# A change to a kernel

A Trainium2 kernel in raw Bass. Each change is traced through the code before it is run; then its result is given, and at the end why.

## The inputs

From the reference program:

~~~python
kernel_name = 'mk_hybrid_d1_jaxref_r8_50ffb7'
~~~

The reference program's inputs, by name, type and shape:

~~~text
L0_attn_a_x: float32 [16, 256, 128]
L0_attn_a_Wq: float32 [128, 128]
L0_attn_a_Wk: float32 [128, 128]
L0_attn_a_Wv: float32 [128, 128]
L0_attn_a_Wo: float32 [128, 128]
L0_attn_a_bo: float32 [128]
L0_attn_a_rel_emb: float32 [32, 16]
L0_attn_b_Wq: float32 [128, 1024]
L0_attn_b_Wkv: float32 [128, 2048]
L0_attn_b_Wout: float32 [1024, 128]
L0_attn_b_bout: float32 [128]
L0_ffn_gate_w: float32 [16, 128]
L0_ffn_Wg: float32 [16, 256, 128]
L0_ffn_Wu: float32 [16, 256, 128]
L0_ffn_Wd: float32 [16, 128, 256]
L0_ffn_Ws_g: float32 [256, 128]
L0_ffn_Ws_u: float32 [256, 128]
L0_ffn_Ws_d: float32 [128, 256]
~~~

## The kernel

This version passes the check below. Parts that the changes do not touch are left out, as marked.

~~~python
import math
from contextlib import ExitStack, contextmanager
import numpy as np
import concourse.bass as bass
from concourse import mybir
F32 = mybir.dt.float32
F32R = mybir.dt.float32r
BF16 = mybir.dt.bfloat16
ALU = mybir.AluOpType
ACT = mybir.ActivationFunctionType
AX = mybir.AxisListType
NB = 16
N = 256
D = 128
# ... lines 15 to 19 left out
def semaphores(nc, tag, names):
    held = {n: nc.alloc_semaphore(tag + n) for n in names.split()}
# ... lines 22 to 24 left out
def need(eng, sem, value):
    if isinstance(value, int) and value <= 0:
        return
    eng.wait_ge(sem, value)
def values(eng, *terms):
    return [t if isinstance(t, int) else eng.snap(t) for t in terms]
def stats_tiles(nc, dve, chain, x, b, stat, mv, gate):
# ... lines 32 to 35 left out
    for half in range(NH):
        last = nc.vector.bn_aggr(mv[:, half, :], stat[:, half, :])
    return last
def rstd_tiles(nc, pool, mv, consts, rstd, added, count):
    two = lambda c: consts[:, c:c + 1].broadcast_to([128, NH])
    nc.gpsimd.tensor_tensor(rstd[:, 0, :], mv[:, :, 1], two(0), ALU.add).then_inc(added, 1)
    pool.wait_ge(added, count)
    return nc.gpsimd.tensor_tensor(rstd[:, 1, :], rstd[:, 0, :], two(1), ALU.pow)
def norm_tiles(nc, x, b, mv, rstd, xn):
    for half in range(NH):
        last = nc.vector.tensor_scalar(xn[:, half, :], x[:, 2 * b + half, :], mv[:, half, 0:1],
                                       rstd[:, 1, half:half + 1], ALU.subtract, ALU.mult)
    return last
class Chain:
# ... lines 50 to 54 left out
    def reach(self, n=None):
        self.eng.wait_ge(self.sem, self.base + (self.n if n is None else n))
    def close(self):
        assert self.n == self.links, (self.n, self.links)
def causal_attention(nc, ctx, x, ident, x_in, wq, wk, wv, wo, bo, rel_emb, buckets):
    H, DH = 16, 8
    GROUPS, GH = 4, 4
    SCALE = DH ** -0.5
    LT, LP, LN_ = 2, 4, 6
# ... lines 64 to 66 left out
    def sb(name, shape, dt=F32):
        return ctx.enter_context(nc.sbuf_tensor("a_" + name, shape, dt))
    def bank(name):
        return ctx.enter_context(nc.psum_tensor("a_" + name, [128, 512], F32))
# ... lines 71 to 77 left out
    stat, mv, rstd = sb("stat", [128, NH, 6]), sb("mv", [128, NH, 2]), sb("rstd", [128, 2, NH])
    gate, gate2, consts = sb("gate", [128, 1]), sb("gate2", [1, 1]), sb("consts", [128, 2])
    xn = sb("xn", [128, NH, D])
# ... lines 81 to 96 left out
    S, PT = [bank("S0"), bank("S1")], [bank("PT0"), bank("PT1")]
    OT, ON, QK, M = bank("OT"), bank("ON"), bank("QK"), bank("M")
    names = ("w_loaded rel_loaded hot_loaded x0_loaded x_loaded bo_loaded w_split dist_done dist_copied dist_stored "
             "bias_loaded v_cleared prep mv veps rstd sc mx ex tr ptv pta ot ots on o of ofs wo x_done xn_r xt xth xtl qk q1 rs q2 q3 kept "
             "packed v vs xb msk norm")
# ... lines 102 to 119 left out
    def _(sp):
        for n, w in enumerate((wq, wk, wv, wo)):
            sp.dma_start(w_in[:, n, :], w).then_inc(s["w_loaded"], 16)
# ... lines 123 to 135 left out
        def pack(b, par):
            for p, ready in ((0, "q1"), (1, "q2"), (2, "q3")):
                sp.wait_ge(s[ready], b + 1)
# ... lines 139 to 147 left out
        def iteration(b, par, attend, prep):
            if prep:
# ... lines 150 to 152 left out
    def _(pool):
# ... lines 154 to 162 left out
        def prep_r(b):
            pool.wait_ge(s["mv"], b + 1)
            rstd_tiles(nc, pool, mv, consts, rstd, s["veps"], b + 1).then_inc(s["rstd"], 1)
        def prep(b):
# ... lines 167 to 169 left out
            nc.gpsimd.tensor_tensor(part[2][:, :], rest[:, :], part[1][:, :], ALU.subtract).then_inc(s["q3"], 1)
            pool.wait_ge(s["bo_loaded"], 16)
            pool.wait_ge(s["xn_r"], b + 1)
            nc.gpsimd.tensor_tensor(x[:, bass.ds(2 * b, 2), :], x[:, bass.ds(2 * b, 2), :],
                                    bo_all[:, :].rearrange("p (a d) -> p a d", a=1).broadcast_to([128, NH, D]),
                                    ALU.add).then_inc(s["xb"], 1)
        prep_r(0)
        prep(0)
        def iteration(b, par, attend, pr):
            if pr:
                prep_r(b + 1)
                prep(b + 1)
        stepper(pool, iteration)
    @blk.tensor
    def _(pe):
# ... lines 185 to 188 left out
        def transpose_x(b):
# ... lines 190 to 193 left out
            for half in range(NH):
                last = nc.tensor.transpose(M[:, 128 * half:128 * half + 128], xn[:, half, :], ident[:, :])
            last.then_inc(s["xt"], 1)
        def project(b):
            pe.wait_ge(s["w_split"], 2)
            pe.wait_ge(s["xtl"], b + 1)
            need(pe, s["rs"], b)
            for side in range(2):
                out = QK[:, N * side:N * side + N]
                nc.tensor.matmul(out, w_hi[:, side, :], xt_hi[:, :], start=True, stop=False)
                nc.tensor.matmul(out, w_hi[:, side, :], xt_lo[:, :], start=False, stop=False)
                last = nc.tensor.matmul(out, w_lo[:, side, :], xt_hi[:, :], start=False, stop=True)
            last.then_inc(s["qk"], 1)
            for half in range(NH):
                out, cols = M[:, D * half:D * half + D], slice(128 * half, 128 * half + 128)
                nc.tensor.matmul(out, xt_hi[:, cols], w_hi[:, 2, :], start=True, stop=False)
                nc.tensor.matmul(out, xt_lo[:, cols], w_hi[:, 2, :], start=False, stop=False)
                last = nc.tensor.matmul(out, xt_hi[:, cols], w_lo[:, 2, :], start=False, stop=True)
            last.then_inc(s["v"], 1)
        def scores(b, par, h):
            if h == 0:
                pe.wait_ge(s["packed"], 16 * NDMA * (b + 1))
            need(pe, s["mx"], H * b + h - 1)
            q, k = qk_pack[0][par][:, h, :], qk_pack[1][par][:, h, :]
            nc.tensor.matmul(S[h % 2][:, 0:128], q[:, 0:128], k[:, 0:128], start=True, stop=True)
            nc.tensor.matmul(S[h % 2][:, 128:384], q[:, 128:256], k[:, :], start=True, stop=True).then_inc(s["sc"], 1)
# ... lines 220 to 235 left out
        def attend_v(b, par, j):
            pe.wait_ge(s["pta"], N_EV_ACT * b + j + 1)
            pe.wait_ge(s["ptv"], (H - N_EV_ACT) * b + 3 * j + 3)
            if j == 0:
                pe.wait_ge(s["vs"], b + 1)
            need(pe, s["ots"], GROUPS * b + j)
            for kt, cols, src in ((0, slice(0, 256), slice(0, 256)), (1, slice(128, 256), slice(256, 384))):
# ... lines 243 to 254 left out
        def turn_back(b, free_of):
            pe.wait_ge(s["o"], GROUPS * (b + 1))
            need(pe, s["vs"], free_of)
# ... lines 258 to 267 left out
        project(0)
        def iteration(b, par, attend, prep):
            for step in range(H if attend else 12):
                if attend:
                    scores(b, par, step)
                n, h = lagged(b, step, LT)
                if real(n) and (attend or step < LT):
# ... lines 275 to 281 left out
                if step == 3 and prep:
                    transpose_x(b + 1)
                if step == 5 and prep:
                    project(b + 1)
                if step == 9 and real(b - 1):
                    turn_back(b - 1, b + 2 if prep else 0)
# ... lines 288 to 291 left out
    def _(act):
        def prep_a(b):
            act.wait_ge(s["xt"], b + 1)
            need(act, s["v"], b)
            nc.scalar.copy(xt_hi[:, :], M[:, 0:N]).then_inc(s["xth"], 1)
        def prep_b(b):
            act.wait_ge(s["qk"], b + 1)
            need(act, s["kept"], 96 * b)
            nc.scalar.copy(part[0][:, :], QK[:, :]).then_inc(s["q1"], 1)
        def prep_c(b, par):
# ... lines 302 to 305 left out
            nc.scalar.copy(v_pad[par][:, :, :, 0:DH],
                           M[:, 0:NH * D].rearrange("p (t h r) -> p t h r", t=NH, r=DH)).then_inc(s["vs"], 1)
        def prep_d(b):
            act.wait_ge(s["rs"], b + 1)
            nc.scalar.copy(part[1][:, :], rest[:, :]).then_inc(s["q2"], 1)
        def exps(b, h):
            act.wait_ge(s["mx"], H * b + h + 1)
            nc.scalar.activation(prob[h % 4][:, 0:128], prob[h % 4][:, 0:128], ACT.Exp, bias=shift[:, h % 4, 0:1], scale=-1.0)
            nc.scalar.activation(prob[h % 4][:, 128:384], prob[h % 4][:, 128:384], ACT.Exp, bias=shift[:, h % 4, 1:2],
                                 scale=-1.0).then_inc(s["ex"], 1)
        def copy_p(b, h):
# ... lines 317 to 321 left out
            nc.scalar.copy(prob_t[h % 8][:, :], PT[h % 2][:, 0:384]).then_inc(s["pta"], 1)
        def copy_o(b, j):
            act.wait_ge(s["ot"], GROUPS * b + j + 1)
            need(act, s["on"], GROUPS * b + j)
            nc.scalar.copy(o_t[:, :], OT[:, 0:N]).then_inc(s["ots"], 1)
# ... lines 327 to 330 left out
        def iteration(b, par, attend, prep):
            for step in range(H if attend else 12):
                if attend:
                    exps(b, step)
                n, h = lagged(b, step, LT)
                if ev_act(h) and real(n) and (attend or step < LT):
# ... lines 337 to 340 left out
                if prep:
# ... lines 342 to 349 left out
                if step == 9 and real(b - 1):
                    act.wait_ge(s["of"], b)
                    nc.scalar.copy(of_t[:, :], M[:, 0:N]).then_inc(s["ofs"], 1)
        stepper(act, iteration)
    @blk.vector
    def _(dve):
        dve.wait_ge(s["w_loaded"], 64)
        nc.vector.tensor_copy(w_hi[:, :, :], w_in[:, 0:3, :]).then_inc(s["w_split"], 1)
        dve.wait_ge(s["w_split"], 1)
        nc.vector.tensor_tensor(w_lo[:, :, :], w_in[:, 0:3, :], w_hi[:, :, :].bitcast(F32), ALU.subtract).then_inc(s["w_split"], 1)
# ... lines 360 to 362 left out
        def prep_a(b):
            chain = Chain(dve, s["prep"], 3, b)
            need(dve, s["xb"], b)
            stats_tiles(nc, dve, chain, x, b, stat, mv, gate).then_inc(s["mv"], 1)
            chain.close()
        def prep_n(b):
            dve.wait_ge(s["rstd"], b + 1)
            need(dve, s["xt"], b)
            norm_tiles(nc, x, b, mv, rstd, xn).then_inc(s["xn_r"], 1)
        def prep_b(b):
            dve.wait_ge(s["xth"], b + 1)
            nc.vector.tensor_tensor(xt_lo[:, :], M[:, 0:N], xt_hi[:, :].bitcast(F32), ALU.subtract).then_inc(s["xtl"], 1)
        def prep_c(b):
            dve.wait_ge(s["q1"], b + 1)
            need(dve, s["q3"], b)
            nc.vector.tensor_tensor(rest[:, :], QK[:, :], part[0][:, :], ALU.subtract).then_inc(s["rs"], 1)
        def copy_and_bias(b, h, cb, ch, attend, copy):
            if attend:
                dve.wait_ge(s["sc"], H * b + h + 1)
                need(dve, s["tr"], H * b + h - 3)
            if copy:
# ... lines 384 to 391 left out
            if attend:
                nc.vector.tensor_tensor_reduce(out=prob[h % 4][:, 0:128], in0=S[h % 2][:, 0:128], in1=bias[:, h, 128:256],
                                               scale=-SCALE, scalar=BIG, op0=ALU.add, op1=ALU.min,
                                               accum_out=shift[:, h % 4, 0:1])
                nc.vector.tensor_tensor_reduce(out=prob[h % 4][:, 128:384], in0=S[h % 2][:, 128:384], in1=bias[:, h, :],
                                               scale=-SCALE, scalar=BIG, op0=ALU.add, op1=ALU.min,
                                               accum_out=shift[:, h % 4, 1:2]).then_inc(s["mx"], 1)
        def normalise(b, j):
            dve.wait_ge(s["on"], GROUPS * b + j + 1)
            turned = ON[:, 0:NH * 128].rearrange("p (t g r) -> p t g r", t=NH, g=GH)
            nc.vector.reciprocal(r_sum[:, :, :], turned[:, :, :, DH]).then_inc(s["norm"], 1)
# ... lines 403 to 405 left out
            nc.vector.tensor_tensor(
                o[:, :, GH * DH * j:GH * DH * (j + 1)].rearrange("p t (g r) -> p t g r", g=GH), turned[:, :, :, 0:DH],
# ... lines 408 to 415 left out
        def iteration(b, par, attend, prep):
            for step in range(H if attend else 12):
                n, h = lagged(b, step, LT)
                copy_and_bias(b, step, n, h, attend, not ev_act(h) and real(n) and (attend or step < LT))
# ... lines 420 to 422 left out
                if prep:
# ... lines 424 to 431 left out
                if step == 11 and real(b - 1):
                    dve.wait_ge(s["wo"], b)
                    dve.wait_ge(s["xb"], b)
                    tiles = bass.ds(2 * (b - 1), 2)
                    nc.vector.tensor_tensor(x[:, tiles, :], x[:, tiles, :], M[:, 0:N].rearrange("p (t d) -> p t d", t=NH),
                                            ALU.add).then_inc(s["x_done"], 1)
# ... lines 438 to 446 left out
def within(b, count):
    return not isinstance(b, int) or 0 <= b < count
def expert_choice_ffn(nc, tag, x, ident, gate_w, wg, wu, wd, ws_g, ws_u, ws_d, slots):
    E, F, CAP = 16, 256, 32
# ... lines 451 to 455 left out
    NG = NB // BG
    with ExitStack() as ctx:
        def sb(name, shape, dt=F32):
            return ctx.enter_context(nc.sbuf_tensor(tag + name, shape, dt))
# ... lines 460 to 469 left out
        with ExitStack() as mid:
            eo_all = mid.enter_context(nc.sbuf_tensor(tag + "eo_all", [128, NB, NJ, D], F32))
            with ExitStack() as sub:
                xg_hi = sub.enter_context(nc.sbuf_tensor(tag + "xg_hi", [128, E, NB, CAP], F32R))
# ... lines 474 to 480 left out
def normalise_and_share(nc, tag, ctx, x, ident, gate_w, ws_g, ws_u, ws_d, slots, logits, xn_all, slot, E, F, FT, CAP):
    sb = lambda name, shape, dt=F32: ctx.enter_context(nc.sbuf_tensor(tag + name, shape, dt))
    bank = lambda name: ctx.enter_context(nc.psum_tensor(tag + name, [128, 512], F32))
    C = 2 * F + E
# ... lines 485 to 487 left out
    stat, mv, rstd = sb("stat", [128, NH, 6]), sb("mv", [128, 2, NH, 2]), sb("rstd", [128, 2, 2, NH])
    xn = [sb(f"xn{u}", [128, NH, D]) for u in range(2)]
# ... lines 490 to 494 left out
    L, Y = bank("L"), bank("Y")
    names = "w_loaded d_loaded split ready mv veps rstd prep xn kept xt xth xtl gu lg lgc gel hid y xadd"
# ... lines 497 to 500 left out
    def _(sp):
        for src, at in ((ws_g, 0), (ws_u, F), (gate_w, 2 * F)):
            sp.dma_start(w_in[:, at:at + src.shape[1]], src).then_inc(s["w_loaded"], 16)
# ... lines 504 to 506 left out
    def _(pool):
        nc.gpsimd.memset(consts[:, 0:1], EPS)
        nc.gpsimd.memset(consts[:, 1:2], -0.5).then_inc(s["ready"], 1)
        pool.wait_ge(s["ready"], 1)
        def iteration(it, par):
            if within(it, NB):
                pool.wait_ge(s["mv"], it + 1)
                need(pool, s["xn"], it - 1)
                rstd_tiles(nc, pool, mv[:, par], consts, rstd[:, par], s["veps"], it + 1).then_inc(s["rstd"], 1)
            b = it - 1
            if within(b, NB):
                pool.wait_ge(s["xn"], b + 1)
                nc.gpsimd.tensor_copy(xn_all[:, bass.ds(2 * b, NH), :], xn[1 - par][:, :, :]).then_inc(s["kept"], 1)
# ... lines 520 to 522 left out
    def _(dve):
        dve.wait_ge(s["w_loaded"], 48)
        dve.wait_ge(s["split"], 1)
        nc.vector.tensor_tensor(w_lo[:, :], w_in[:, :], w_hi[:, :].bitcast(F32), ALU.subtract).then_inc(s["split"], 1)
        def iteration(it, par):
            b = it - 2
            if within(b, NB):
                dve.wait_ge(s["xth"], b + 1)
                need(dve, s["lg"], b - 1)
                nc.vector.tensor_tensor(xt_lo[par][:, :], XT[par][:, 0:N], xt_hi[par][:, :].bitcast(F32),
                                        ALU.subtract).then_inc(s["xtl"], 1)
            b = it - 4
            if within(b, NB):
                dve.wait_ge(s["y"], b + 1)
                nc.vector.tensor_tensor(x[:, bass.ds(2 * b, NH), :], x[:, bass.ds(2 * b, NH), :],
                                        Y[:, 0:N].rearrange("p (t d) -> p t d", t=NH), ALU.add).then_inc(s["xadd"], 1)
            b = it - 3
            if within(b, NB):
# ... lines 541 to 545 left out
            if within(b, NB):
                dve.wait_ge(s["rstd"], b + 1)
                need(dve, s["xt"], b - 1)
                need(dve, s["kept"], b - 1)
                norm_tiles(nc, x, b, mv[:, 1 - par], rstd[:, 1 - par], xn[1 - par]).then_inc(s["xn"], 1)
            if within(it, NB):
                chain = Chain(dve, s["prep"], 3, it)
                stats_tiles(nc, dve, chain, x, it, stat, mv[:, par], gate).then_inc(s["mv"], 1)
# ... lines 554 to 556 left out
    def _(act):
        act.wait_ge(s["w_loaded"], 48)
        nc.scalar.copy(w_hi[:, :], w_in[:, :]).then_inc(s["split"], 1)
        def iteration(it, par):
            b = it - 1
            if within(b, NB):
                act.wait_ge(s["xt"], b + 1)
                need(act, s["lg"], b - 1)
                nc.scalar.copy(xt_hi[1 - par][:, :], XT[1 - par][:, 0:N]).then_inc(s["xth"], 1)
            b = it - 2
            if within(b, NB):
# ... lines 568 to 572 left out
                nc.scalar.copy(logits[:, :, bass.ds(b, 1), :].rearrange("p t a e -> p t (a e)"),
# ... lines 574 to 576 left out
    def _(pe):
        pe.wait_ge(s["d_loaded"], 32)
        pe.wait_ge(s["split"], 2)
        def iteration(it, par):
            b = it - 1
            if within(b, NB):
                pe.wait_ge(s["xn"], b + 1)
                need(pe, s["xtl"], b - 1)
                for half in range(NH):
                    last = nc.tensor.transpose(XT[1 - par][:, 128 * half:128 * half + 128], xn[1 - par][:, half, :],
                                               ident[:, :])
                last.then_inc(s["xt"], 1)
            b = it - 2
            if within(b, NB):
                pe.wait_ge(s["xtl"], b + 1)
                need(pe, s["hid"], b - 1)
                for bank_, at in ((G[par], 0), (U[par], F)):
                    for t in range(FT):
                        out, cols = bank_[:, N * t:N * t + N], slice(at + 128 * t, at + 128 * t + 128)
# ... lines 596 to 600 left out
                for half in range(NH):
                    out, rows, cols = L[:, E * half:E * half + E], slice(128 * half, 128 * half + 128), slice(2 * F, C)
                    nc.tensor.matmul(out, xt_hi[par][:, rows], w_hi[:, cols], start=True, stop=False)
                    nc.tensor.matmul(out, xt_lo[par][:, rows], w_hi[:, cols], start=False, stop=False)
                    last = nc.tensor.matmul(out, xt_hi[par][:, rows], w_lo[:, cols], start=False, stop=True)
                last.then_inc(s["lg"], 1)
            b = it - 3
            if within(b, NB):
# ... lines 609 to 616 left out
def route(nc, tag, ctx, ident, logits, weight, place, E, CAP, BG, NG):
    sb = lambda name, shape, dt=F32: ctx.enter_context(nc.sbuf_tensor(tag + name, shape, dt))
# ... lines 619 to 623 left out
    W = [ctx.enter_context(nc.psum_tensor(tag + f"W{g}", [128, 512], F32)) for g in range(NG)]
    P = [ctx.enter_context(nc.psum_tensor(tag + f"P{g}", [128, 512], F32)) for g in range(NG)]
    s = ctx.enter_context(semaphores(nc, tag, "low exped link weighed turned back"))
# ... lines 627 to 634 left out
    def _(pe):
        pe.wait_ge(s["weighed"], 1)
        for g in range(NG):
            for half in range(NH):
                tiles = weight[:, half, BG * g:BG * (g + 1), :].rearrange("p b e -> p (b e)")
                last = nc.tensor.transpose(W[g][:, 128 * half:128 * half + 128], tiles, ident[:, :])
            last.then_inc(s["turned"], 1)
        for g in range(NG):
# ... lines 643 to 646 left out
            last.then_inc(s["turned"], 1)
    @blk.vector
    def _(dve):
# ... lines 650 to 655 left out
        nc.vector.tensor_tensor(low[:, :, :], flat(logits), over(top[:, :]), ALU.subtract).then_inc(s["low"], 1)
        nc.vector.memset(ones[:, :], 1.0)
        dve.wait_ge(s["exped"], 1)
        link(nc.vector.tensor_reduce(total[:, 0, :], low[:, :, :], AX.X, ALU.add))
        link(nc.vector.reciprocal(total[:, 1, :], total[:, 0, :]))
        nc.vector.tensor_tensor(flat(weight), low[:, :, :], over(total[:, 1, :]), ALU.mult).then_inc(s["weighed"], 1)
        for g in range(NG):
            dve.wait_ge(s["turned"], g + 1)
            last = nc.vector.tensor_copy(left[0][:, g, :], W[g][:, 0:N])
# ... lines 665 to 673 left out
        for g in range(NG):
            last = nc.vector.tensor_tensor_scan(count[:, g, :], ones[:, :], chosen[:, g, :], 0.0, ALU.mult, ALU.add)
# ... lines 676 to 678 left out
        for g in range(NG):
            dve.wait_ge(s["turned"], NG + g + 1)
# ... lines 681 to 687 left out
def gather(nc, tag, ctx, xn_all, place, slot, xg_hi, xg_lo, E, CAP):
    sb = lambda name, shape, dt=F32: ctx.enter_context(nc.sbuf_tensor(tag + name, shape, dt))
    bank = lambda name: ctx.enter_context(nc.psum_tensor(tag + name, [128, 512], F32))
# ... lines 691 to 694 left out
    s = ctx.enter_context(semaphores(nc, tag, "hi lo hot got outh outl"))
# ... lines 696 to 698 left out
    def _(pool):
        def iteration(it, par):
            if within(it, NB):
                pool.wait_ge(s["hi"], it + 1)
                need(pool, s["got"], it - 1)
                nc.gpsimd.tensor_tensor(xs_lo[par][:, :, :], xn_all[:, bass.ds(2 * it, NH), :],
                                        xs_hi[par][:, :, :].bitcast(F32), ALU.subtract).then_inc(s["lo"], 1)
        pipelined(pool, iteration, NB, DEPTH, LEAD)
    @blk.scalar
    def _(act):
        def iteration(it, par):
            if within(it, NB):
                need(act, s["got"], it - 1)
                nc.scalar.copy(xs_hi[par][:, :, :], xn_all[:, bass.ds(2 * it, NH), :]).then_inc(s["hi"], 1)
            b = it - 1
            if within(b, NB):
                act.wait_ge(s["got"], b + 1)
                nc.scalar.copy(xg_hi[:, :, bass.ds(b, 1), :].rearrange("p e a c -> p e (a c)"),
# ... lines 717 to 719 left out
    def _(dve):
        def iteration(it, par):
            if within(it, NB):
# ... lines 723 to 727 left out
            if within(b, NB):
# ... lines 729 to 733 left out
    def _(pe):
        def iteration(it, par):
            if within(it, NB):
# ... lines 737 to 746 left out
def experts(nc, tag, ctx, xg_hi, xg_lo, wg, wu, wd, eo_all, E, F, FT, CAP):
    S = NB * CAP
    ST = S // 128
    UNROLL = 4
    sb = lambda name, shape, dt=F32: ctx.enter_context(nc.sbuf_tensor(tag + name, shape, dt))
    bank = lambda name: ctx.enter_context(nc.psum_tensor(tag + name, [128, 512], F32))
# ... lines 753 to 756 left out
    act_g = sb("act_g", [128, FT, S])
    hid = [sb(f"hid{u}", [128, FT, S]) for u in range(2)]
# ... lines 759 to 806 left out
    def _(act):
        def iteration(e, u, i):
            if within(e, E):
                act.wait_ge(s[f"w_in{u % 2}"], 32 * half_count(e, u, i))
                need(act, s["gu"], FT * (e - 1))
                nc.scalar.copy(w_hi[u % 2][:, :, :], w_in[u % 2][:, :, :]).then_inc(s["w_hi"], 1)
            e, u = e - 1, (u - 1) % UNROLL
            if within(e, E):
# ... lines 815 to 820 left out
    def _(pool):
        def iteration(e, u, i):
            if within(e, E):
                pool.wait_ge(s["w_hi"], e + 1)
                nc.gpsimd.tensor_tensor(w_lo[u % 2][:, :, :], w_in[u % 2][:, :, :], w_hi[u % 2][:, :, :].bitcast(F32),
                                        ALU.subtract).then_inc(s["w_lo"], 1)
# ... lines 827 to 847 left out
    def _(pe):
# ... lines 849 to 857 left out
        def iteration(e, u, i):
            if within(e, E):
                pe.wait_ge(s["w_lo"], e + 1)
                hi = xg_hi[:, bass.ds(e, 1), :, :].rearrange("p a b c -> p (a b c)")
                lo = xg_lo[:, bass.ds(e, 1), :, :].rearrange("p a b c -> p (a b c)")
                for t in range(FT):
                    need(pe, s["hid"], FT * (e - 1) + t + 1)
                    for k, bank_ in enumerate((G[t], U[t])):
                        cols = slice(128 * t, 128 * t + 128)
                        nc.tensor.matmul(bank_[:, :], w_hi[u % 2][:, k, cols], hi, start=True, stop=False)
                        nc.tensor.matmul(bank_[:, :], w_hi[u % 2][:, k, cols], lo, start=False, stop=False)
                        last = nc.tensor.matmul(bank_[:, :], w_lo[u % 2][:, k, cols], hi, start=False, stop=True)
# ... lines 870 to 873 left out
def combine(nc, tag, ctx, x, ident, place, weight, slot, eo_all, E, CAP, NJ):
    sb = lambda name, shape, dt=F32: ctx.enter_context(nc.sbuf_tensor(tag + name, shape, dt))
    bank = lambda name: ctx.enter_context(nc.psum_tensor(tag + name, [128, 512], F32))
# ... lines 877 to 885 left out
    def _(pool):
        def iteration(it, par):
            if within(it, NB):
# ... lines 889 to 894 left out
    def _(dve):
        def iteration(it, par):
            if within(it, NB):
# ... lines 898 to 902 left out
            if within(b, NB):
# ... lines 904 to 907 left out
            if within(b, NB):
                dve.wait_ge(s["y"], b + 1)
                nc.vector.tensor_tensor(x[:, bass.ds(2 * b, NH), :], x[:, bass.ds(2 * b, NH), :],
                                        Y[par][:, 0:N].rearrange("p (t d) -> p t d", t=NH), ALU.add).then_inc(s["xadd"], 1)
        pipelined(dve, iteration, NB, DEPTH, LEAD)
    @blk.scalar
    def _(act):
        def iteration(it, par):
            b = it - 1
            if within(b, NB):
                act.wait_ge(s["t0"], b + 1)
                need(act, s["y"], b - 1)
                nc.scalar.copy(mix_t[1 - par][:, 0:2, :], T[1 - par][0][:, :].rearrange("p (j s) -> p j s", j=2)).then_inc(s["ta"], 1)
        pipelined(act, iteration, NB, DEPTH, LEAD)
    @blk.tensor
    def _(pe):
        def iteration(it, par):
            if within(it, NB):
# ... lines 926 to 932 left out
                                T[par][k][:, at:at + 128],
                                mix[par][:, half, 4 * j:4 * j + 4, :].rearrange("p e c -> p (e c)"), ident[:, :])
                    last.then_inc(s[signal], 1)
            b = it - 1
            if within(b, NB):
                pe.wait_ge(s["ta"], b + 1)
                pe.wait_ge(s["tv"], b + 1)
                need(pe, s["xadd"], b - 1)
                for half in range(NH):
                    for j in range(NJ):
                        rows = eo_all[:, bass.ds(b, 1), j, :].rearrange("p a d -> p (a d)")
                        last = nc.tensor.matmul(Y[1 - par][:, D * half:D * half + D],
                                                mix_t[1 - par][:, j, 128 * half:128 * half + 128], rows,
                                                start=(j == 0), stop=(j == NJ - 1))
                last.then_inc(s["y"], 1)
        pipelined(pe, iteration, NB, DEPTH, LEAD)
def rotary_attention(nc, ctx, x, ident, wqk, wv, wout, bout, cos, sin):
    H, DH = 16, 64
    PAIRS = H // 2
    W = 2 * N
    LT, LS, LP, LO = 2, 4, 4, 5
    def sb(name, shape, dt=F32):
        return ctx.enter_context(nc.sbuf_tensor("b_" + name, shape, dt))
    def bank(name):
        return ctx.enter_context(nc.psum_tensor("b_" + name, [128, 512], F32))
    CW = 3 * H * DH
    VC = 2 * H * DH
    w_in, w_hi, w_lo = sb("w_in", [128, CW]), sb("w_hi", [128, CW], F32R), sb("w_lo", [128, CW], F32R)
    w_out = sb("w_out", [128, PAIRS, D])
    b_all = sb("b_all", [128, D])
    turn_c, turn_s = sb("turn_c", [128, W]), sb("turn_s", [128, W])
    stat, mv, rstd = sb("stat", [128, NH, 6]), sb("mv", [128, NH, 2]), sb("rstd", [128, 2, NH])
    gate, consts, ones = sb("gate", [128, 1]), sb("consts", [128, 2]), sb("ones", [128, 1, 1, 1])
    xn = sb("xn", [128, NH, D])
    xt_hi, xt_lo = sb("xt_hi", [128, N], F32R), sb("xt_lo", [128, N], F32R)
# ... lines 968 to 974 stand in the diff
    shift, total, r_sum = sb("shift", [128, 4, 2]), sb("total", [128, 4, 2]), sb("r_sum", [128, 4, 2])
    r_wide = [sb(f"r_wide{u}", [128, NH, 2, DH]) for u in range(2)]
    r_t = sb("r_t", [128, N])
# ... lines 978 to 984 stand in the diff
    DRAIN = 10
    def stepper(eng, iteration):
        iteration(0, 0, True, True)
        with eng.Fori(0, LOOPS) as i:
            for u in range(2):
                iteration(2 * i + 1 + u, (1 + u) % 2, True, True)
        iteration(NB - 1, (NB - 1) % 2, True, False)
        iteration(NB, NB % 2, False, False)
    def lagged(b, step, lag):
        return (b, step - lag) if step >= lag else (b - 1, step - lag + H)
    def due(b, step, lag, attend):
        n, h = lagged(b, step, lag)
        return (n, h) if (not isinstance(n, int) or n >= 0) and (attend or step < lag) else None
    def projecting(b, step, prep):
        if step in (1, 3):
# ... lines 1000 to 1005 stand in the diff
    Y_STEP = 5
    blk = ctx.enter_context(nc.Block())
    @blk.sync
    def _(sp):
        sp.dma_start(w_in[:, 0:VC], wqk).then_inc(s["w_loaded"], 16)
        sp.dma_start(w_in[:, VC:CW], wv).then_inc(s["w_loaded"], 16)
        sp.dma_start(turn_c[:, :], cos).then_inc(s["c_loaded"], 16)
        sp.dma_start(turn_s[:, :], sin).then_inc(s["c_loaded"], 16)
        sp.dma_start(w_out[:, :, :], wout.rearrange("(t p) d -> p t d", p=128)).then_inc(s["c_loaded"], 16)
        sp.dma_start(b_all[:, :], bout.rearrange("(a d) -> a d", a=1).broadcast_to([128, D])).then_inc(s["c_loaded"], 16)
    @blk.gpsimd
    def _(pool):
        nc.gpsimd.memset(consts[:, 0:1], EPS)
        nc.gpsimd.memset(consts[:, 1:2], -0.5)
        nc.gpsimd.memset(ones[:, :, :, :], 1.0).then_inc(s["ready"], 1)
        pool.wait_ge(s["ready"], 1)
        pool.wait_ge(s["c_loaded"], 64)
        def prep_r(b):
            pool.wait_ge(s["mv"], b + 1)
            rstd_tiles(nc, pool, mv, consts, rstd, s["veps"], b + 1).then_inc(s["rstd"], 1)
        def prep_x(b):
            pool.wait_ge(s["xn"], b + 1)
            nc.gpsimd.tensor_tensor(x[:, bass.ds(2 * b, 2), :], x[:, bass.ds(2 * b, 2), :],
                                    b_all[:, :].rearrange("p (a d) -> p a d", a=1).broadcast_to([128, NH, D]),
                                    ALU.add).then_inc(s["xb"], 1)
        def rotate(b, p):
            pool.wait_ge(s["sw"], PAIRS * b + p + 1)
# ... lines 1033 to 1040 stand in the diff
            two = r_sum[:, h % 4 - 1:h % 4 + 1, :].rearrange("p h (t a) -> p t h a", a=1)
            nc.gpsimd.tensor_tensor(r_wide[(h // 2) % 2][:, :, :, :], two.broadcast_to([128, NH, 2, DH]),
                                    ones[:, :, :, :].broadcast_to([128, NH, 2, DH]), ALU.mult).then_inc(s["rw"], 1)
        prep_r(0)
        prep_x(0)
        for p in range(PAIRS - 2):
# ... lines 1047 to 1056 stand in the diff
                    prep_x(b + 1)
        stepper(pool, iteration)
    @blk.tensor
    def _(pe):
        pe.wait_ge(s["c_loaded"], 64)
        pe.wait_ge(s["split"], 1)
        def transpose_x(b):
            pe.wait_ge(s["xn"], b + 1)
            need(pe, s["sw"], PAIRS * b)
            for half in range(NH):
                last = nc.tensor.transpose(QK[:, 128 * half:128 * half + 128], xn[:, half, :], ident[:, :])
            last.then_inc(s["xt"], 1)
        def project(b, p):
            pe.wait_ge(s["xtl"], b + 1)
            need(pe, s["sw"], PAIRS * b + p)
            for k in range(2):
                out, cols = QK[:, N * k:N * k + N], slice(128 * (2 * p + k), 128 * (2 * p + k) + 128)
                nc.tensor.matmul(out, w_hi[:, cols], xt_hi[:, :], start=True, stop=False)
                nc.tensor.matmul(out, w_hi[:, cols], xt_lo[:, :], start=False, stop=False)
                last = nc.tensor.matmul(out, w_lo[:, cols], xt_hi[:, :], start=False, stop=True)
            last.then_inc(s["qkp"], 1)
        def project_v(b, c):
            pe.wait_ge(s["xtl"], b + 1)
            need(pe, s["vs"], 4 * b + c)
            if c == 0:
                need(pe, s["xadd"], b - 1)
            rows = slice(128 * (c // 2), 128 * (c // 2) + 128)
            cols = slice(VC + 512 * (c % 2), VC + 512 * (c % 2) + 512)
            nc.tensor.matmul(VY[:, :], xt_hi[:, rows], w_hi[:, cols], start=True, stop=False)
# ... lines 1086 to 1098 stand in the diff
            need(pe, s["pt"], H * b + h - 1)
            for t in range(NH):
                for kt in range(NH):
                    last = nc.tensor.transpose(PT[h % 2][:, N * kt + 128 * t:N * kt + 128 * t + 128],
                                               prob[h % 4][:, t, 128 * kt:128 * kt + 128], ident[:, :])
            last.then_inc(s["tr"], 1)
        def attend_v(b, par, p):
            pe.wait_ge(s["pt"], H * b + 2 * p + 2)
            if p == 0:
                pe.wait_ge(s["vs"], 4 * (b + 1))
            need(pe, s["o"], PAIRS * b + p)
            for kt in range(NH):
                for g in range(2):
                    h = 2 * p + g
                    last = nc.tensor.matmul(OT[DH * g:DH * g + DH, 0:N], v[par][:, kt, DH * h:DH * h + DH],
                                            prob_t[h % 4][:, kt, :], start=(kt == 0), stop=(kt == NH - 1))
            last.then_inc(s["ot"], 1)
        def turn_sums(b, p):
            pe.wait_ge(s["rw"], PAIRS * b + p + 1)
            need(pe, s["nts"], PAIRS * b + p)
            for t in range(NH):
                last = nc.tensor.transpose(M[:, 128 * t:128 * t + 128],
                                           r_wide[p % 2][:, t, :, :].rearrange("p h d -> p (h d)"), ident[:, :])
            last.then_inc(s["nt"], 1)
        def project_out(b):
            pe.wait_ge(s["o"], PAIRS * (b + 1))
            pe.wait_ge(s["vs"], 4 * min(b + 2, NB) if isinstance(b, int) else 4 * (b + 2))
            for half in range(NH):
                for p in range(PAIRS):
                    last = nc.tensor.matmul(VY[:, D * half:D * half + D], o_t[:, p, 128 * half:128 * half + 128],
                                            w_out[:, p, :], start=(p == 0), stop=(p == PAIRS - 1))
            last.then_inc(s["y"], 1)
        transpose_x(0)
        for p in range(PAIRS - 2):
            project(0, p)
        for c in range(4):
# ... lines 1135 to 1146 stand in the diff
                    attend_v(nh[0], par if step >= LP else 1 - par, nh[1] // 2)
                if (nh := due(b, step, LS, attend)) is not None and nh[1] % 2:
# ... lines 1149 to 1154 stand in the diff
    @blk.scalar
    def _(act):
        act.wait_ge(s["w_loaded"], 32)
        nc.scalar.copy(w_hi[:, :], w_in[:, :]).then_inc(s["hi"], 1)
        def prep_t(b):
            act.wait_ge(s["xt"], b + 1)
            need(act, s["qkp"], PAIRS * b)
            need(act, s["vp"], 4 * b)
            nc.scalar.copy(xt_hi[:, :], QK[:, 0:N]).then_inc(s["xth"], 1)
        def copy_v(b, par, c):
            act.wait_ge(s["vp"], 4 * b + c + 1)
            need(act, s["ot"], PAIRS * (b - 1))
            nc.scalar.copy(v[par][:, c // 2, 512 * (c % 2):512 * (c % 2) + 512], VY[:, :]).then_inc(s["vs"], 1)
        def exps(b, h):
            act.wait_ge(s["mx"], H * b + h + 1)
            need(act, s["tr"], H * b + h - 3)
            for t in range(NH):
                last = nc.scalar.activation(prob[h % 4][:, t, :], S[h % 2][:, N * t:N * t + N], ACT.Exp,
                                            bias=shift[:, h % 4, t:t + 1], accum_out=total[:, h % 4, t:t + 1])
            last.then_inc(s["ex"], 1)
        def copy_p(b, h):
            act.wait_ge(s["tr"], H * b + h + 1)
            need(act, s["ot"], PAIRS * b + h // 2 - 1)
            nc.scalar.copy(prob_t[h % 4][:, :, :], PT[h % 2][:, :].rearrange("p (k q) -> p k q", k=NH)).then_inc(s["pt"], 1)
        def copy_sums(b, p):
# ... lines 1180 to 1198 stand in the diff
    @blk.vector
    def _(dve):
        dve.wait_ge(s["hi"], 1)
        nc.vector.tensor_tensor(w_lo[:, :], w_in[:, :], w_hi[:, :].bitcast(F32), ALU.subtract).then_inc(s["split"], 1)
        dve.wait_ge(s["c_loaded"], 64)
        def prep_a(b):
            chain = Chain(dve, s["prep"], 3, b)
            need(dve, s["xb"], b)
            stats_tiles(nc, dve, chain, x, b, stat, mv, gate).then_inc(s["mv"], 1)
            chain.close()
        def prep_n(b):
            dve.wait_ge(s["rstd"], b + 1)
            need(dve, s["xt"], b)
            norm_tiles(nc, x, b, mv, rstd, xn).then_inc(s["xn"], 1)
        def prep_b(b):
            dve.wait_ge(s["xth"], b + 1)
            nc.vector.tensor_tensor(xt_lo[:, :], QK[:, 0:N], xt_hi[:, :].bitcast(F32), ALU.subtract).then_inc(s["xtl"], 1)
        def rotate(b, p):
            dve.wait_ge(s["qkp"], PAIRS * b + p + 1)
# ... lines 1218 to 1223 stand in the diff
            nc.vector.tensor_reduce(shift[:, h % 4, :], S[h % 2][:, :].rearrange("p (t k) -> p t k", t=NH), AX.X,
                                    ALU.max, negate=True).then_inc(s["mx"], 1)
        def inverse(b, h):
            dve.wait_ge(s["ex"], H * b + h + 1)
            need(dve, s["rw"], PAIRS * b + h // 2 - 1)
            nc.vector.reciprocal(r_sum[:, h % 4, :], total[:, h % 4, :]).then_inc(s["rc"], 1)
        def normalise(b, p):
            dve.wait_ge(s["ot"], PAIRS * b + p + 1)
            dve.wait_ge(s["nts"], PAIRS * b + p + 1)
            if p == 0:
                need(dve, s["y"], b)
            nc.vector.tensor_tensor(o_t[:, p, :], OT[:, 0:N], r_t[:, :], ALU.mult).then_inc(s["o"], 1)
        prep_a(0)
        prep_n(0)
# ... lines 1238 to 1255 stand in the diff
                    tiles = bass.ds(2 * (b - 1), 2)
                    nc.vector.tensor_tensor(x[:, tiles, :], x[:, tiles, :], VY[:, 0:N].rearrange("p (t d) -> p t d", t=NH),
                                            ALU.add).then_inc(s["xadd"], 1)
                if prep and step == 0:
                    prep_a(b + 1)
                if prep and step == 2:
                    prep_n(b + 1)
        stepper(dve, iteration)
def distance_buckets():
    hot = np.zeros((33, 384), np.float32)
    for u in range(384):
        n = 127 - u + 128
        if n < 0:
            hot[32, u] = 1.0
        elif n < 16:
            hot[n, u] = 1.0
        else:
            hot[min(16 + int(math.log(n / 16) / math.log(8) * 16 + 1e-9), 31), u] = 1.0
    return hot
def load_constants(nc, x, x_in, ident, ident_in, with_x):
    with nc.semaphore("ident_loaded") as loaded, nc.Block() as blk:
        @blk.sync
        def _(sp):
            sp.dma_start(ident[:, :], ident_in).then_inc(loaded, 16)
            if with_x:
                sp.dma_start(x[:, :, :], x_in.rearrange("b (t p) d -> p (b t) d", p=128)).then_inc(loaded, 16)
            sp.wait_ge(loaded, 32 if with_x else 16)
def store(nc, x, out):
    with nc.semaphore("stored") as stored, nc.Block() as blk:
        @blk.sync
        def _(sp):
            sp.dma_start(out.rearrange("b (t p) d -> p (b t) d", p=128), x[:, :, :]).then_inc(stored, 16)
            sp.wait_ge(stored, 16)
def build(nc, t, out, parts=("a", "f1", "b", "f2")):
# ... lines 1290 to 1339 left out
~~~

## The check

Each version is built for the chip and then run in the instruction-level simulator with its race detector on. The run must end, and the outputs must be finite and agree with the reference within bounds. A version can fail by a data race, a semaphore race, a deadlock, NaN or inf, wrong values, a read of memory that it has not written, or a refusal by the build. The simulator fills memory that was never written with NaN and refuses most reads of bytes that still belong to an earlier tile.

## Change 1, to the kernel above

~~~diff
--- before.py
+++ after.py
@@ -968,7 +968,8 @@
     swapped = [sb(f"swapped{u}", [128, W]) for u in range(2)]
     scaled = [sb(f"scaled{u}", [128, W]) for u in range(2)]
     turned = sb("turned", [128, W])
-    qk = sb("qk", [128, PAIRS, W])
+    qk = [sb(f"qk{u}", [128, W]) for u in range(2)]
+    qk_hi, qk_lo = sb("qk_hi", [128, PAIRS, W], F32R), sb("qk_lo", [128, PAIRS, W], F32R)
     v = [sb(f"v{u}", [128, NH, H * DH]) for u in range(2)]
     prob = [sb(f"prob{n}", [128, 2, N]) for n in range(4)]
     prob_t = [sb(f"prob_t{n}", [128, 2, N]) for n in range(4)]
@@ -978,7 +979,7 @@
     o_t = sb("o_t", [128, PAIRS, N])
     S, PT = [bank("S0"), bank("S1")], [bank("PT0"), bank("PT1")]
     OT, M, QK, VY = bank("OT"), bank("M"), bank("QK"), bank("VY")
-    names = ("w_loaded c_loaded hi split ready prep mv veps rstd xn xb xt xth xtl qkp sw tu qk vp vs "
+    names = ("w_loaded c_loaded hi split ready prep mv veps rstd xn xb xt xth xtl qkp sw tu qk qh ql vp vs "
              "sc mx ex tr pt rc rw nt nts ot o y xadd")
     s = ctx.enter_context(semaphores(nc, "b_", names))
     LOOPS = (NB - 2) // 2
@@ -1000,6 +1001,12 @@
             return (b, PAIRS - 2 + step // 2) if within(b, NB) else None
         if step % 2 and prep:
             return b + 1, step // 2 - 2
+        return None
+    def splitting(b, step, prep):
+        if step in (1, 3, 5):
+            return (b, PAIRS - 3 + step // 2) if within(b, NB) else None
+        if step % 2 and prep:
+            return b + 1, step // 2 - 3
         return None
     X_STEP = 4
     V_STEPS = (6, 8, 10, 12)
@@ -1033,8 +1040,8 @@
             need(pool, s["qk"], PAIRS * b + p)
             nc.gpsimd.tensor_tensor(turned[:, :], swapped[p % 2][:, :], turn_s[:, :], ALU.mult).then_inc(s["tu"], 1)
             pool.wait_ge(s["tu"], PAIRS * b + p + 1)
-            need(pool, s["sc"], H * (b - 1) + 2 * p + 2)
-            nc.gpsimd.tensor_tensor(qk[:, p, :], scaled[p % 2][:, :], turned[:, :], ALU.add).then_inc(s["qk"], 1)
+            need(pool, s["ql"], PAIRS * b + p - 1)
+            nc.gpsimd.tensor_tensor(qk[p % 2][:, :], scaled[p % 2][:, :], turned[:, :], ALU.add).then_inc(s["qk"], 1)
         def widen(b, h):
             pool.wait_ge(s["rc"], H * b + h + 1)
             need(pool, s["nt"], PAIRS * b + h // 2 - 1)
@@ -1047,10 +1054,10 @@
             rotate(0, p)
         def iteration(b, par, attend, prep):
             for step in range(H if attend else DRAIN):
+                if (nh := due(b, step, LT, attend)) is not None and nh[1] % 2:
+                    widen(*nh)
                 if (pq := projecting(b, step, prep)) is not None:
                     rotate(*pq)
-                if (nh := due(b, step, LT, attend)) is not None and nh[1] % 2:
-                    widen(*nh)
                 if prep and step == 0:
                     prep_r(b + 1)
                 if prep and step == 2:
@@ -1086,13 +1093,14 @@
             nc.tensor.matmul(VY[:, :], xt_lo[:, rows], w_hi[:, cols], start=False, stop=False)
             nc.tensor.matmul(VY[:, :], xt_hi[:, rows], w_lo[:, cols], start=False, stop=True).then_inc(s["vp"], 1)
         def scores(b, h):
-            pe.wait_ge(s["qk"], PAIRS * b + h // 2 + 1)
+            pe.wait_ge(s["ql"], PAIRS * b + h // 2 + 1)
             need(pe, s["ex"], H * b + h - 1)
             rows = slice(DH * (h % 2), DH * (h % 2) + DH)
-            q, k = qk[rows, h // 2, 0:N], qk[rows, h // 2, N:W]
             for t in range(NH):
-                last = nc.tensor.matmul(S[h % 2][:, N * t:N * t + N], q[:, 128 * t:128 * t + 128], k[:, :],
-                                        start=True, stop=True)
+                out, q, k = S[h % 2][:, N * t:N * t + N], slice(128 * t, 128 * t + 128), slice(N, W)
+                nc.tensor.matmul(out, qk_hi[rows, h // 2, q], qk_hi[rows, h // 2, k], start=True, stop=False)
+                nc.tensor.matmul(out, qk_hi[rows, h // 2, q], qk_lo[rows, h // 2, k], start=False, stop=False)
+                last = nc.tensor.matmul(out, qk_lo[rows, h // 2, q], qk_hi[rows, h // 2, k], start=False, stop=True)
             last.then_inc(s["sc"], 1)
         def transpose_p(b, h):
             pe.wait_ge(s["ex"], H * b + h + 1)
@@ -1135,12 +1143,10 @@
             project_v(0, c)
         def iteration(b, par, attend, prep):
             for step in range(H if attend else DRAIN):
-                if (pq := projecting(b, step, prep)) is not None:
-                    project(*pq)
+                if attend:
+                    scores(b, step)
                 if step == X_STEP and prep:
                     transpose_x(b + 1)
-                if attend:
-                    scores(b, step)
                 if (nh := due(b, step, LT, attend)) is not None:
                     transpose_p(*nh)
                 if (nh := due(b, step, LP, attend)) is not None and nh[1] % 2:
@@ -1149,6 +1155,8 @@
                     turn_sums(nh[0], nh[1] // 2)
                 if step == Y_STEP and not (isinstance(b, int) and b == 0):
                     project_out(b - 1)
+                if (pq := projecting(b, step, prep)) is not None:
+                    project(*pq)
                 if step in V_STEPS and prep:
                     project_v(b + 1, V_STEPS.index(step))
         stepper(pe, iteration)
@@ -1180,19 +1188,27 @@
             act.wait_ge(s["nt"], PAIRS * b + p + 1)
             need(act, s["o"], PAIRS * b + p)
             nc.scalar.copy(r_t[:, :], M[:, 0:N]).then_inc(s["nts"], 1)
+        def split_hi(b, p):
+            act.wait_ge(s["qk"], PAIRS * b + p + 1)
+            need(act, s["sc"], H * (b - 1) + 2 * p + 2)
+            nc.scalar.copy(qk_hi[:, p, :], qk[p % 2][:, :]).then_inc(s["qh"], 1)
         prep_t(0)
+        for p in range(PAIRS - 3):
+            split_hi(0, p)
         for c in range(4):
             copy_v(0, 0, c)
         def iteration(b, par, attend, prep):
             for step in range(H if attend else DRAIN):
+                if attend:
+                    exps(b, step)
                 if step == X_STEP and prep:
                     prep_t(b + 1)
-                if attend:
-                    exps(b, step)
                 if (nh := due(b, step, LT, attend)) is not None:
                     copy_p(*nh)
                 if (nh := due(b, step, LS, attend)) is not None and nh[1] % 2:
                     copy_sums(nh[0], nh[1] // 2)
+                if (pq := splitting(b, step, prep)) is not None:
+                    split_hi(*pq)
                 if step in V_STEPS and prep:
                     copy_v(b + 1, 1 - par, V_STEPS.index(step))
         stepper(act, iteration)
@@ -1218,6 +1234,10 @@
             need(dve, s["qk"], PAIRS * b + p - 1)
             nc.vector.tensor_tensor(scaled[p % 2][:, :], QK[:, :], turn_c[:, :], ALU.mult)
             nc.vector.stream_shuffle(swapped[p % 2][:, :], QK[:, :], [i ^ 1 for i in range(32)]).then_inc(s["sw"], 1)
+        def split_lo(b, p):
+            dve.wait_ge(s["qh"], PAIRS * b + p + 1)
+            nc.vector.tensor_tensor(qk_lo[:, p, :], qk[p % 2][:, :], qk_hi[:, p, :].bitcast(F32),
+                                    ALU.subtract).then_inc(s["ql"], 1)
         def greatest(b, h):
             dve.wait_ge(s["sc"], H * b + h + 1)
             need(dve, s["ex"], H * b + h - 3)
@@ -1238,18 +1258,20 @@
         prep_b(0)
         for p in range(PAIRS - 2):
             rotate(0, p)
+            if p:
+                split_lo(0, p - 1)
         def iteration(b, par, attend, prep):
             for step in range(H if attend else DRAIN):
                 if attend:
                     greatest(b, step)
-                if (pq := projecting(b, step, prep)) is not None:
-                    rotate(*pq)
                 if step == X_STEP and prep:
                     prep_b(b + 1)
                 if (nh := due(b, step, LT, attend)) is not None:
                     inverse(*nh)
                 if (nh := due(b, step, LO, attend)) is not None and nh[1] % 2:
                     normalise(nh[0], nh[1] // 2)
+                if (pq := projecting(b, step, prep)) is not None:
+                    rotate(*pq)
                 if step == Y_STEP and not (isinstance(b, int) and b == 0):
                     dve.wait_ge(s["y"], b)
                     dve.wait_ge(s["xb"], b)
~~~

### Trace

1. The hunks, in the diff's order.
 - Buffers: `qk` goes from one `[128, PAIRS, W]` F32 tile to two `[128, W]` tiles. `qk_hi` and `qk_lo`, each `[128, PAIRS, W]` F32R, are new.
 - Names: semaphores `qh` and `ql` are added.
 - `splitting(b, step, prep)` is added beside `projecting`.
 - Pool `rotate`: the gate on `sc` becomes a gate on `ql`, and the target becomes `qk[p % 2]`.
 - Pool iteration: `widen` moves ahead of `rotate`.
 - PE `scores`: it waits on `ql` instead of `qk`, and issues three F32R matmuls per half into bank `S[h % 2]`.
 - PE iteration: `scores` comes first, `project` moves after `project_out`.
 - ACT: `split_hi` is defined, called for five pairs in the prologue, and called in the iteration through `splitting`. `exps` moves first.
 - DVE: `split_lo` is defined.
 - DVE prologue and iteration: `if p: split_lo(0, p - 1)` is added, and `rotate` moves after `normalise`.

2. Space. The old `qk` took 8 * 512 * 4 = 16 KiB per partition. The new tiles take 2 * 2 + 16 + 16 = 36 KiB, a growth of 20 KiB. The large tiles of this stage come to:
 - `w_in`/`w_hi`/`w_lo` 36, `w_out` 4, turn tables 4;
 - `swapped`/`scaled`/`turned` 10, the qk group 36;
 - `v` 16, `prob` and `prob_t` 16, `o_t` 8;
 - `x` 16, and about 7 of small ones.

 That is near 153 KiB, against about 208 KiB usable by the Trainium skill's SBUF page. How `build` scopes the stages is left out. The printed sum leaves wide room.

3. Operand legality. `split_hi` is an ACT copy from SBUF F32 to SBUF F32R. `split_lo` is a DVE subtract with both inputs starting at partition 0, so the quadrant rule for two SBUF inputs is met. Matmul operands are `qk_hi[rows, ...]` with `rows` 0:64 or 64:128, and the output is 256 fp32 columns of one bank. Each half's group runs start, middle, stop before the next half's `start=True`. The skill's PSUM page says that flag clears bits and not data, so the finished first half survives. Even and odd heads use different banks. Nothing here is illegal.

4. Pair indices. `projecting` gives step 1 -> (b, 6), step 3 -> (b, 7), step 5 -> (b+1, 0), up to step 15 -> (b+1, 5). `splitting` gives step 1 -> (b, 5), 3 -> (b, 6), 5 -> (b, 7), 7 -> (b+1, 0), up to 15 -> (b+1, 4). With five prologue splits, `splitting` yields every pair exactly once. The function itself is consistent.

5. Does the prologue already hang? Pool `rotate(0, p)` has `need(pool, s["ql"], PAIRS * b + p - 1)`. For p = 0 and 1 there is no wait; for p = 2 it needs `ql` >= 1; for p = 5 it needs 4. DVE issues rotate 0, rotate 1, split_lo 0, rotate 2, split_lo 1, ..., rotate 5, split_lo 4. `rotate(0, 2)` on DVE needs `qk` >= 1, and split_lo 0 needs `qh` >= 1. ACT's `split_hi(0, 0)` needs `qk` >= 1, which pool rotate 0 provides without `ql`. For p = 5, pool needs `ql` = 4 from split_lo 3, which follows DVE rotate 4, which needs `qk` >= 3. No cycle. The prologue ends with `qk` = 6, `qh` = 5, `ql` = 5.

6. Reuse of `qk[p % 2]`. Pool's write for p = 2 overwrites pair 0, read by ACT (`split_hi`) and DVE (`split_lo`). `ql` >= 1 means split_lo 0 completed, and that one waited for `qh` >= 1, so both reads are finished. For p = 6, `ql` >= 5 covers pair 4. The write of `qk_hi` before its PE read is covered through `qh` to `ql`. The slots are ordered.

7. Who raises `ql` after the prologue? The only line that increments it is in `split_lo`: `ALU.subtract).then_inc(s["ql"], 1)`. Its printed call is `split_lo(0, p - 1)` under `for p in range(PAIRS - 2)` with `if p:`, which is p = 1..5, five increments. Could a call stand in the DVE iteration?
 - After the change that body runs: `greatest`, `prep_b`, `inverse`, `normalise`, `rotate(*pq)`, then the `Y_STEP` block.
 - The remaining lines after the hunk are printed: the `tiles` addition, `prep_a`, `prep_n`, `stepper(dve, iteration)`.
 - The last DVE hunk covers old lines 1238 to 1255, which are exactly the lines the kernel marks as standing in the diff. No unseen line remains in this body.

 `splitting` is called in the ACT iteration alone, and only for `split_hi`. DVE `rotate` is also whole across its hunk and contains no subtract. So `ql` stops at 5 for the whole run.

8. Iteration 0 with `ql` = 5.
 - Pool step 1: `rotate(0, 6)` needs `ql` >= 5, which passes. `qk` becomes 7.
 - Pool step 3: `rotate(0, 7)` needs `ql` >= 8 * 0 + 7 - 1 = 6. This never arrives, and Pool stops after its `sw` and `qk` waits have passed. (`sw` reaches 8, because DVE `rotate(0, 7)` needs only `qk` >= 6.)
 - ACT step 1: `split_hi(0, 5)` needs `qk` >= 6, passes. Step 3: `split_hi(0, 6)` needs 7, passes. Step 5: `split_hi(0, 7)` needs `qk` >= 8, which only the stopped Pool could give. ACT stops.
 - PE: `scores(0, h)` for h = 0..9 asks `ql` >= h // 2 + 1, at most 5. For h = 10 it asks 6. PE cannot pass step 10, and the missing `ex` and `rw` counts hold it sooner: `turn_sums` for pair 1 comes at step 7 and needs `rw` >= 2, while Pool's `widen` of pair 1 stands at step 5, behind the stopped step 3.
 - DVE then waits for scores, exponentials or sums that the others no longer produce.

 No schedule supplies the sixth `ql`; the increment is absent, not late.

9. Does something fail before this point? The reordering deserves a look.
 - Pool's `widen(0, 1)` at step 3 now precedes `rotate(0, 7)`. It needs `rc` >= 2 from DVE `inverse(0, 1)` at step 3. DVE reaches it after `greatest(0, 3)`, which needs `sc` >= 4 and hence `ql` >= 2, already present.
 - PE step 3 issues `scores(0, 3)`, which needs `ex` >= 2, then `transpose_p(0, 1)`, then `project(0, 7)`, which needs `sw` >= 7 from DVE step 1. All are reachable.
 - ACT runs `exps` ahead of `split_hi`, so `ex` comes out without the split.
 - PE `transpose_x(1)` writes `QK` at step 4 only after `sw` >= 8, so both DVE reads of pair 7 in `rotate` are done.

 None of these opens a race or an unwritten read. `qk_lo` is read only for pairs 0 to 4, which the prologue wrote.

10. Weighing. The one certain fault is the missing `split_lo` call in the DVE iteration: `ql` is stuck at 5 while Pool needs 6 at step 3 of iteration 0, and PE needs 6 for head 10. It is met on every schedule, in the first batch, before any output of this stage is finished. The new buffers, their reuse and the operands hold. The forecast is a hang in which Pool, ACT, PE and DVE wait for ever.

Verdict before the run: it deadlocks (chance of passing: 2 in 100).

### Result

The version deadlocked.

~~~text
DeadlockException: Deadlock detected!
simulate(): machine quiescent with 8 timeline(s) still parked — deadlock:
  The program has branches, so an instruction said to be still to come may never run.
  Core 0: PL is stuck at I-5082 (TensorTensor, kernel.py:1044): b_ql (Sem120) is 5 and must be >= 6. Everything found on this core that adds to it has run; DVE I-8185 (TensorTensor, kernel.py:1239) is the last in program order.
  Core 0: DVE is stuck at I-8249 (EventSemaphore, just before kernel.py:1235): b_qkp (Sem115) is 9 and must be >= 10. PE I-5690 (Matmult, kernel.py:1083) would add 1, but comes 9 instructions after I-5680, where PE is stuck; 22 more instructions would add to it.
  Core 0: PE is stuck at I-5680 (EventSemaphore, just before kernel.py:1128): b_rw (Sem129) is 1 and must be >= 2. PL I-5084 (TensorTensor, kernel.py:1049) would add 1, but comes 1 instruction after I-5082, where PL is stuck; 30 more instructions would add to it.
  Core 0: SP is stuck at I-9051 (EventSemaphore, just after kernel.py:1022): barrier_Pool_Activation_PE_DVE_SP_release (Sem97) is 0 and must be >= 1. PL I-9054 (EventSemaphore, just before kernel.py:23) would add 4, but comes 207 instructions after I-5082, where PL is stuck; 12 more instructions would add to it.
  Core 0: ACT is stuck at I-7333 (TensorCopy, kernel.py:1194): b_qk (Sem118) is 7 and must be >= 8. PL I-5082 (TensorTensor, kernel.py:1044) would add 1, but PL is stuck at it; 24 more instructions would add to it.
~~~

## Trying a fix

Steps 7 and 8 found it: `b_ql` is 5 and Pool's `rotate(0, 7)` needs 6, because the DVE `iteration` never calls `split_lo`. A repair must supply pairs 5 to 7 and all later ones, after `rotate(*pq)`, mirroring the ACT `splitting` call.

~~~diff
--- before.py
+++ after.py
@@ -1273,4 +1273,6 @@
                 if (pq := projecting(b, step, prep)) is not None:
                     rotate(*pq)
+                if (pq := splitting(b, step, prep)) is not None:
+                    split_lo(*pq)
                 if step == Y_STEP and not (isinstance(b, int) and b == 0):
                     dve.wait_ge(s["y"], b)
~~~

`split_lo(0, 5)` at step 1 raises `ql` to 6, which Pool needs at step 3; steps 3 and 5 give 7 and 8, and later pairs follow in order. Each call needs `qh` from the same ACT step, fed by Pool two steps earlier, so no cycle appears. Overwrites of `qk_lo` are ordered through `sc` and `qh`. The remaining risk is a hidden wait cycle or the accuracy of the split scores; both look small. Chance of passing: 92 in 100.

The patched version passed the check.

The run confirms that the added `splitting` call in the DVE `iteration` lets every wait end, with no race reported and values within bounds; the patched version was not run on a chip. The patch cures the fault: it supplies the missing increments and the missing writes of `qk_lo`. It takes back nothing of the change and adds no wait beyond those already inside `split_lo`.

## Why change 1 failed

A wait for at least a count ends only if the program raises the semaphore that far; the rule comes from the code and the message. Before the change, PE's `scores` waited on `qk`, which Pool's `rotate` raised for every pair in prologue and loop, and Pool's own gate was `sc`. A chip would hang as well, because the increment is absent from the program (not run on a chip).

The trace in hindsight. The forecast was right. Step 7 decided it, by counting the calls of `split_lo`, and step 8 placed Pool, ACT and PE where the message shows them. One sentence of step 8 is false: DVE does not stop waiting for scores, exponentials or sums. The message and the code place it in `rotate(1, 1)`, waiting for a projection that PE no longer issues. The verdict does not rest on that sentence. The result also bears out step 5, that the prologue does not hang, and step 2, that the tiles fit, which rested partly on the left-out `build`. The patched version keeps the buffers and the reordering that steps 6 and 9 cleared.

To carry over. When a stage is split across two engines and software-pipelined, with a prologue and a loop body, check that each engine's loop calls its half: count the increments of each semaphore whose increments or waits the change touches against the largest value any wait asks for. A sufficient count is necessary, but it does not rule out a cycle of waits.
